# A change to a kernel

A Trainium2 kernel in raw Bass. Each change is traced through the code before it is run; then its result is given, and at the end why.

## The inputs

From the reference program:

~~~python
kernel_name = 'mk_macaron_d2_jaxref_r8_3a67de'
~~~

The reference program's inputs, by name, type and shape:

~~~text
L0_attn_x: float32 [2, 1024, 128]
L0_attn_W_kqv: float32 [384, 128]
L0_attn_W_proj: float32 [128, 128]
L0_attn_q_norm_w: float32 [8]
L0_attn_k_norm_w: float32 [8]
L0_ffn_w_qr: float32 [4, 128]
L0_ffn_w_kvr: float32 [4, 128]
L0_ffn_w_q: float32 [4, 512, 128]
L0_ffn_w_kv: float32 [4, 1024, 128]
L0_ffn_w_out: float32 [4, 128, 512]
L0_ffn_null_kv: float32 [2, 4, 8, 1, 64]
L0_ffn_null_token: float32 [1, 1, 128]
L1_attn_Wq: float32 [128, 128]
L1_attn_Wk: float32 [128, 128]
L1_attn_Wv: float32 [128, 128]
L1_attn_Wp: float32 [128, 128]
L1_attn_bp: float32 [128]
L1_attn_conv_w: float32 [128, 3]
L1_attn_conv_b: float32 [128]
L1_ffn_ln_w: float32 [128]
L1_ffn_Wg: float32 [128, 8]
L1_ffn_bg: float32 [8]
L1_ffn_W1a: float32 [8, 128, 512]
L1_ffn_b1a: float32 [8, 512]
L1_ffn_W1b: float32 [8, 128, 512]
L1_ffn_b1b: float32 [8, 512]
L1_ffn_W2: float32 [8, 512, 128]
L1_ffn_b2: float32 [8, 128]
~~~

## The kernel

This version passes the check below. Parts that the changes do not touch are left out, as marked.

~~~python
from contextlib import ExitStack
import concourse.bass as bass
from concourse import mybir
P, LOG_P = 128, 7
B, T, D = 2, 1024, 128
NT = B * T // P
TB = T // P
HALF = 512
SEG = T // 4
spot = lambda t: (t % 2, 32 * (t % (T // P) // 2) + 16 * (t // (T // P)))
NC = B * T // HALF
G, NQ, NK, FH, FDH = 4, 128, 64, 8, 64
# ... lines 13 to 30 left out
E_, F_ = 8, 512
# ... lines 32 to 38 left out
LOWEST = -3.0e38
C_ID, C_IOTA, C_ROW1, C_SPARE, C_K, C_ISQ, C_ISK, C_I8 = 0, 128, 256, 257, 258, 259, 260, 261
C_MASK, C_COS, C_SIN = 272, 400, 464
C_UPPER, C_N = 528, 656
AW_KQV, AW_PROJ, AW_NW, AW_NWT, AW_N = 0, 384, 512, 528, 530
# ... lines 44 to 52 stand in the diff
    for n in range(NNARROW):
        order.append((HT * NWIDE + n, 1))
        for _ in range(RUNS[n] if n < len(RUNS) else 0):
            order.append((HT * wide, HT))
            wide += 1
    return order
TILES = _tiles()
NTILE = len(TILES)
COLS, PICKS = HT * NWIDE + NNARROW, 2 * NT
# ... lines 62 to 64 left out
RC_NARROW = RC_WIDE + NTILE
RC_HALF = RC_NARROW + NTILE
RC_COL = RC_HALF + NTILE
RC_SPARE = RC_COL + COLS
RC_TOK = RC_SPARE + COLS
RC_MTOK = RC_TOK + PICKS
RC_N = RC_MTOK + PICKS
# ... lines 72 to 77 stand in the diff
by_act = lambda t: t % 2 == 1
KEYS_DVE = (4, 9, 14)
KEYS_ACT = [t for t in range(NT) if t not in KEYS_DVE]
SIGNALS = {
    "ffn": dict(logits=3, L=1, scaled=2, pos=2, posT=2, S=NT, gather=B, XG=B, sigp=2, expsig=2,
                proj=2 * G, T=G, V=G, st_out=16 * 4, st_in=16, ST=4, score=G * B, shifted=G * B, expd=G * B, rsum=G * B,
                prob=G * B - 1, last_prob=1, PTp=G * B, PT=G * B, outp=G * B, o_high=G * B, o_rest=G * B, O=2 * G * B, scat=NT, shares=1, nulls=2, nullk=B,
# ... lines 85 to 91 stand in the diff
    with ctx:
        sems = {}
        kinds = ["ffn", "attn", "ffn", "moe", "lin", "moe"][start:n_sub]
        last = len(kinds) - 1
        def sem(name, i=None):
            if i is not None and name not in _EVERY and name not in _ROOTS and name != "offset":
                name = f"{kinds[i]}_{name}"
            if name not in sems:
                sems[name] = ctx.enter_context(nc.semaphore(name))
            return sems[name]
        def at(name, i, n):
            if name in _EVERY:
                return sem(name), n + i * _EVERY[name]
            if name in _ROOTS:
                return sem(name), n + sum(B if kind in ("attn", "lin") else 1 for kind in kinds[:i])
            if name == "offset":
                return sem(name), n + sum(dict(attn=0, lin=B).get(kind, 1) for kind in kinds[:i])
            before = kinds[:i].count(kinds[i])
            return sem(name, i), n + (before * SIGNALS[kinds[i]][name] if before else 0)
        def x_of(i, c):
            return (sem("x_chunk"), NC * (i - 1) + c + 1) if i else (sem(f"chunk_in{c}"), 16)
        def landed(n, slots):
            return 16 * sum(TILES[m % NTILE][1] for m in range(n % slots, n + 1, slots))
        def sb(name, shape, dt=F32):
            return ctx.enter_context(nc.sbuf_tensor(name, shape, dt))
        X = sb("X", [P, NT, D])
# ... lines 118 to 126 left out
        stats = sb("stats", [P, NT, 6])
# ... lines 128 to 145 left out
        ps = ctx.enter_context(nc.psum_tensor("ps", [P, 8, HALF], F32))
        def carve(sizes, space=None):
            at, views = 0, {}
            carve.at = {}
            space = arena[:, :] if space is None else space
# ... lines 151 to 158 left out
        ident = consts[:, C_ID:C_ID + P]
# ... lines 160 to 166 left out
        S = rounded("S", carve.at["S"], [P, B, TB, SLOTS])
# ... lines 168 to 183 left out
        L, LW, GT, EQ, CE = (v[k] for k in ("L", "LW", "GT", "EQ", "CE"))
# ... lines 185 to 189 left out
        before, whole = L[:, SEG:SEG + P], L[:, SEG + P:SEG + 2 * P]
        whole32 = LW[:, SEG:SEG + 32]
        spread = GT[:, SEG:2 * SEG].rearrange("p (u r) -> p u r", r=32)
        L, LW, GT, EQ, CE = (x[:, 0:SEG] for x in (L, LW, GT, EQ, CE))
# ... lines 194 to 237 left out
        units, nwide, nodd, cwide, codd, cnarrow, step, over_ = (v["expert"][:, E_ * n:E_ * (n + 1)] for n in range(8))
# ... lines 239 to 257 left out
        yf = v["yf"].rearrange("p (t k d) -> p t k d", t=NT, k=2)
# ... lines 259 to 274 left out
        assert sorted((qc, kt) for qc, kts in ORDER for kt in kts) == [(qc, kt) for qc in range(QC) for kt in range(4 * qc + 4)]
# ... lines 276 to 304 left out
        def _(sp):
            for t in range(4):
                sp.dma_start(X[:, 4 * t:4 * t + 4, :], a["x"][:, 4 * t:4 * t + 4, :]).then_inc(sem(f"chunk_in{t}"), 16)
# ... lines 308 to 325 left out
            def attn(i):
                if i:
                    sp.wait_ge(*x_of(i, NC - 1))
                for b in range(B):
                    ts = slice(T * b, T * (b + 1))
# ... lines 331 to 339 left out
                    for hg in range(NHG):
# ... lines 341 to 343 left out
                        for k, dst in enumerate((Qs, Ks)):
                            src = scr[k].rearrange("(h r d) m t -> (r d m) h t", r=2, d=AD)
                            sp.dma_start(dst[:, pair, ts], src[:, pair, ts]).then_inc(sem(stacked(b, hg), i), 16)
                sp.wait_ge(sem("once"), 3)
                unbounded = sp.value_load(flag[0:1, 0:1], min_val=0, max_val=1)
                with sp.If(unbounded > 0):
                    for b in range(B):
                        ts = slice(T * b, T * (b + 1))
                        sp.wait_ge(*at("mx", i, 2 * b + 2))
                        for c in range(3):
                            sp.dma_start(scr_m[c, :, ts], msp[0:AH, c, :]).then_inc(sem("scrm", i), 16)
# ... lines 355 to 359 left out
            def moe(i):
                before = kinds[:i].count("moe")
                if i:
                    sp.wait_ge(*x_of(i, NC - 1))
# ... lines 364 to 371 left out
                for j in range(NTILE):
                    slot = (before * NTILE + j) % WSLOT
                    if j == EARLY:
                        sp.wait_ge(sem(f"xt_in{before * NTILE % XSLOT}"), landed(before * NTILE, XSLOT))
# ... lines 376 to 382 left out
                for c in range(NC):
                    sp.dma_start(yf[:, 4 * c:4 * c + 4].rearrange("p t k d -> p t (k d)"),
                                 yd[HALF * 2 * c:HALF * 2 * (c + 1), :].rearrange("(t p k) d -> p t (k d)", p=P, k=2)
                                 ).then_inc(sem(f"chunk_in{c}"), 16)
# ... lines 387 to 401 left out
            for c in range(NC):
                sp.wait_ge(*x_of(last + 1, c))
                sp.dma_start(out[:, 4 * c:4 * c + 4, :], X[:, 4 * c:4 * c + 4, :]).then_inc(sem("stored"), 16)
            sp.wait_ge(sem("stored"), 16 * NC)
        @block.gpsimd
        def _(pool):
            nc.gpsimd.memset(warm[:, :], 1.0).then_inc(sem("warm"), 1)
            pool.wait_ge(sem("const_in"), 32)
            nc.gpsimd.tensor_scalar(centre, ident, -1.0 / D, None, ALU.add).then_inc(sem("warm"), 1)
            def ffn(i):
                if i == 0:
                    nc.gpsimd.memset(nullvo[:, :, :], 0.0).then_inc(sem("warm"), 1)
                else:
                    pool.wait_ge(*x_of(i, NC - 1))
                for c in range(NC):
                    pool.wait_ge(*at("xn_high", i, 2 * c + 2))
                    ts = slice(4 * c, 4 * c + 4)
# ... lines 419 to 426 left out
                for n, t in enumerate(KEYS_ACT):
# ... lines 428 to 430 left out
                    nc.gpsimd.tensor_tensor(KD[:, n % 8], iota1[:, 0:NK].unsqueeze(1).broadcast_to([P, G, NK]),
                                            posT[:, j, r + G:r + 2 * G].unsqueeze(2).broadcast_to([P, G, NK]),
                                            ALU.subtract).then_inc(sem("kdiff", i), 1)
# ... lines 434 to 439 left out
                nc.gpsimd.tensor_tensor(X[:, :, :], X[:, :, :], Xn[:, :, :], ALU.add).then_inc(sem("nulls", i), 1)
# ... lines 441 to 468 left out
            def lin(i):
                if i:
                    pool.wait_ge(*x_of(i, NC - 1))
# ... lines 472 to 478 left out
            def attn(i):
                if i:
                    pool.wait_ge(*x_of(i, NC - 1))
# ... lines 482 to 496 left out
            def moe(i):
                before = kinds[:i].count("moe")
                def gather(j):
                    slot = (before * NTILE + j) % XSLOT
# ... lines 501 to 509 left out
                nc.gpsimd.tensor_scalar(tsel[:, 0, :], route[:, RC_HALF:RC_HALF + NTILE], over_[:, 0:1], None, ALU.is_ge)
                tiles_of = route[:, RC_WIDE:RC_WIDE + 2 * NTILE].rearrange("p (k j) -> p k j", k=2)
                nc.gpsimd.tensor_tensor(big, tiles_of.unsqueeze(1).broadcast_to([P, E_, 2, NTILE]),
                                        ends_.broadcast_to([P, E_, 2, NTILE]), ALU.subtract).then_inc(sem("passed", i), 1)
# ... lines 514 to 519 left out
                nc.gpsimd.tensor_tensor(tsel[:, 1, :], big[:, 0, 1, :], big[:, 0, 0, :], ALU.subtract).then_inc(sem("passed", i), 1)
# ... lines 521 to 525 left out
                nc.gpsimd.tensor_scalar(tab, big[:, 0, 0, :], float(E_ - 1), 0.0, ALU.min, ALU.add).then_inc(sem("table", i), 1)
# ... lines 527 to 530 left out
                for j in range(NTILE):
                    if j + XSLOT - 1 < NTILE:
                        gather(j + XSLOT - 1)
                    if j == 0:
                        pool.wait_ge(*at("index", i, 2))
                    slot = (before * NTILE + j) % YSLOT
                    pool.wait_ge(*at("y", i, j + 1))
                    col, width = TILES[j]
                    for h in range(width):
# ... lines 540 to 550 stand in the diff
        def _(dve):
            chain = dict(dve_chain=0, maxima_chain=0)
            def link(ins, name="dve_chain"):
# ... lines 554 to 562 stand in the diff
                link(ins)
                if kinds[i] in ("attn", "lin"):
                    if c == 1:
                        variance(i, 0)
                    if c == 2:
                        inverse_root(i, 0)
                        if kinds[i] == "lin":
                            offsets(i, 0)
                            scaled_rows(i, 0)
                    if c == 3:
                        variance(i, 1)
                        if kinds[i] == "lin":
                            inverse_root(i, 1)
                            offsets(i, 1)
                            scaled_rows(i, 1)
                elif c == NC - 1:
                    variance(i, None)
                    inverse_root(i, None)
                    if kinds[i] == "ffn":
                        spread_roots(i)
                    offsets(i, None)
            def tiles(b):
                return range(NT) if b is None else range(TB * b, TB * (b + 1))
            def of_batch(b):
                ts = slice(tiles(b)[0], tiles(b)[-1] + 1)
                return [mv[:, ts, 1]] + [rt[:, k, ts] for k in range(4)]
            def variance(i, b):
                v, var, root, r, w = of_batch(b)
                if kinds[i] == "moe":
# ... lines 592 to 605 left out
                nc.vector.tensor_copy(spread.rearrange("p u (b r) -> p u b r", b=B),
                                      rt[:, 2, :].rearrange("p (b u) -> p u b", b=B).unsqueeze(3).broadcast_to([P, TB, B, 16])
                                      ).then_inc(sem("scaled", i), 1)
            def offsets(i, b):
                ts = slice(tiles(b)[0], tiles(b)[-1] + 1)
# ... lines 611 to 616 stand in the diff
                                                ALU.subtract, ALU.mult).then_inc(sem("xn", i), 1)
            def score_bound():
                dve.wait_ge(sem("smallw_in"), 48)
                link(nc.vector.tensor_tensor(bound[:, 0:AD], attw[:, AW_NW:AW_NW + AD],
                                             attw[:, AW_NW + AD:AW_NW + 2 * AD], ALU.mult))
                link(nc.vector.tensor_reduce(bound[:, AD:AD + 1], bound[:, 0:AD], AX.X, ALU.max,
# ... lines 623 to 628 left out
            def ffn(i):
                if i == 0:
                    dve.wait_ge(sem("const_in"), 32)
                link(nc.vector.tensor_reduce(whole32, ident.rearrange("p (s r) -> p r s", r=32), AX.X, ALU.add))
                four = whole32.unsqueeze(1).broadcast_to([P, 4, 32])
                nc.vector.tensor_copy(whole.rearrange("p (s r) -> p s r", r=32), four)
                nc.vector.tensor_tensor(before.rearrange("p (s r) -> p s r", r=32),
# ... lines 636 to 661 left out
                nc.vector.tensor_reduce(sm[:, 0:1], GT[:, 0:NQ], AX.X, ALU.min)
                link(nc.vector.tensor_reduce(sm[:, 1:2], GT[:, NQ:NQ + NK], AX.X, ALU.min))
# ... lines 664 to 671 left out
                link(nc.vector.tensor_tensor(sm[:, 12:13], consts[:, C_K:C_K + 1], sm[:, 8:9], ALU.subtract))
# ... lines 673 to 697 left out
                        ).then_inc(sem("S", i), 1)
# ... lines 699 to 785 left out
                for c in range(NC):
                    dve.wait_ge(*at("scat", i, 4 * (c + 1)))
                    for j in range(4):
                        summed = ps[:, j, 0:D] if c == 0 else ps[:, (6, 4, 6)[c - 1] + j // 2, 256 * (j % 2):256 * (j % 2) + D]
                        ins = nc.vector.scalar_tensor_tensor(out=X[:, 4 * c + j, :], in0=summed,
                                                             scalar=shares[:, 1, 4 * c + j:4 * c + j + 1],
                                                             in1=X[:, 4 * c + j, :], op0=ALU.mult, op1=ALU.add)
                    ins.then_inc(sem("x_chunk"), 1)
                    dve.wait_ge(*x_of(i + 1, c))
                    if i < last:
                        row_stats(c, i + 1)
            def moe(i):
                before = kinds[:i].count("moe")
# ... lines 799 to 809 left out
                for k in range(2):
                    link(nc.vector.tensor_reduce(top[:, k, :], lg, AX.X, ALU.max))
                    link(nc.vector.tensor_tensor(eq_, lg, wide(top[:, k, :]), ALU.is_equal))
                    link(nc.vector.tensor_tensor(eq_, eq_, backwards, ALU.mult))
                    link(nc.vector.tensor_reduce(rev, eq_, AX.X, ALU.max))
# ... lines 815 to 819 left out
                nc.vector.tensor_tensor(gw[:, 0, :], top[:, 1, :], top[:, 0, :], ALU.subtract).then_inc(sem("pick", i), 1)
# ... lines 821 to 830 left out
                nc.vector.tensor_reduce(nwide, full[:, :, 1::HT], AX.X, ALU.add)
                link(nc.vector.tensor_reduce(units, full, AX.X, ALU.add))
                link(nc.vector.scalar_tensor_tensor(out=nodd, in0=nwide, scalar=-float(HT), in1=units, op0=ALU.mult, op1=ALU.add))
                nc.vector.tensor_tensor_scan(cwide, nwide, nwide, 0.0, ALU.add, ALU.max)
                link(nc.vector.tensor_tensor_scan(codd, nodd, nodd, 0.0, ALU.add, ALU.max))
                link(nc.vector.tensor_scalar(over_, cwide[:, E_ - 1:E_].broadcast_to([P, E_]), -float(NWIDE), 0.0, ALU.add, ALU.max))
# ... lines 837 to 848 stand in the diff
                link(nc.vector.tensor_tensor(re_, re_, lg, ALU.add))
                link(nc.vector.tensor_tensor(q_, oh, re_.unsqueeze(1).broadcast_to([P, 2, NT, E_]), ALU.mult))
                link(nc.vector.tensor_reduce(qv, q_.rearrange("p k t e -> p (k t) e"), AX.X, ALU.add))
                link(nc.vector.tensor_copy(place, qv))
                link(nc.vector.tensor_scalar(col, place, LOG_P, None, ALU.arith_shift_right))
                nc.vector.scalar_tensor_tensor(out=low, in0=col, scalar=-float(P), in1=qv, op0=ALU.mult, op1=ALU.add
# ... lines 855 to 859 left out
                for n in range(PICKS):
# ... lines 861 to 863 left out
                    if n % (PICKS // 4) == PICKS // 4 - 1:
                        ins.then_inc(sem("rows", i), 1)
# ... lines 866 to 876 left out
                def hidden(j):
                    slot, rows = (before * NTILE + j) % WSLOT, P * TILES[j][1]
                    for f in range(FT):
                        k = FT * j + f
                        dve.wait_ge(*at("silu", i, k + 1))
                        nc.vector.scalar_tensor_tensor(out=hT[:, j % 2, f, 0:rows], in0=ps[:, 3 + k % 3, 0:rows],
                                                       scalar=raw[:, slot, EW_BB + f:EW_BB + f + 1], in1=sl[:, k % 3, 0:rows],
                                                       op0=ALU.add, op1=ALU.mult).then_inc(sem("h", i), 1)
                def rows_out(j):
                    n = before * NTILE + j
# ... lines 887 to 894 left out
                    dve.wait_ge(*at("down", i, j + 1))
# ... lines 896 to 898 left out
                    nc.vector.tensor_tensor(y, ps[:, 7 if j == NTILE - 1 else 6, 0:P * width].rearrange("p (h d) -> p h d", h=width),
                                            raw[:, wslot, EW_B2:EW_B2 + D].unsqueeze(1).broadcast_to([P, width, D]), ALU.add
                                            ).then_inc(sem("sum", i), 1)
                    dve.wait_ge(*at("sum", i, j + 1))
                    nc.vector.tensor_tensor(y, y, wt[:, 2, 0:width].unsqueeze(2).broadcast_to([P, width, D]),
                                            ALU.mult).then_inc(sem("y", i), 1)
                for j in range(NTILE + 1):
                    if j < NTILE:
                        hidden(j)
# ... lines 908 to 916 stand in the diff
            def lin(i):
                def local(b):
                    ts = slice(T * b, T * (b + 1))
                    dve.wait_ge(*at("xT", i, 2 * b + 2))
                    link(nc.vector.tensor_scalar(loc[:, ts], XT[:, ts], linc[:, LC_CW + 1:LC_CW + 2], linc[:, LC_CB:LC_CB + 1],
# ... lines 922 to 940 left out
                for c in range(NC):
                    dve.wait_ge(*at("qexp", i, c + 1))
                    sl_ = slice(HALF * c, HALF * (c + 1))
# ... lines 944 to 964 left out
                for c in range(NC):
                    dve.wait_ge(*at("lproj", i, c + 1))
                    xs = X[:, 4 * c:4 * c + 4, :]
                    nc.vector.tensor_tensor(xs, xs, ps[:, c, :].rearrange("p (t d) -> p t d", t=4), ALU.add
                                            ).then_inc(sem("x_chunk"), 1)
                    dve.wait_ge(*x_of(i + 1, c))
                    if i < last:
                        row_stats(c, i + 1)
            def attn(i):
                dve.wait_ge(sem("smallw_in"), 48)
                def square_sums(t):
                    dve.wait_ge(*at("sq", i, t + 1))
                    nc.vector.tensor_reduce(ss[:, t, :], sq[:, t % 2, :].rearrange("p (h d) -> p h d", d=AD),
                                            AX.X, ALU.add).then_inc(sem("ss", i), 1)
# ... lines 979 to 1008 left out
                def rest_of(n):
                    parts, ts, k = parts_of(n)
# ... lines 1011 to 1014 left out
                    nc.vector.scalar_tensor_tensor(out=rest[:, n % 2, :], in0=ps[:, n % 4, :],
                                                   scalar=attw[:, AW_NWT + k:AW_NWT + k + 1], in1=parts[:, 0, ts],
                                                   op0=ALU.mult, op1=ALU.subtract).then_inc(sem("rest", i), 1)
                def third_part(n):
                    parts, ts, k = parts_of(n)
# ... lines 1020 to 1053 left out
                def row_maxima(b):
# ... lines 1055 to 1073 left out
                    link(nc.vector.tensor_tensor(mrest[0:AH, :], two, msp[0:AH, 0, :], ALU.subtract), "maxima_chain")
                    link(nc.vector.tensor_copy(msp[0:AH, 1, :], mrest[0:AH, :]), "maxima_chain")
                    nc.vector.tensor_tensor(msp[0:AH, 2, :], mrest[0:AH, :], msp[0:AH, 1, :], ALU.subtract
# ... lines 1077 to 1083 left out
                def add_projected(c):
                    dve.wait_ge(*at("aproj", i, c + 1))
                    xs = X[:, 4 * c:4 * c + 4, :]
                    nc.vector.tensor_tensor(xs, xs, ps[:, AP_BANK[c], :].rearrange("p (t d) -> p t d", t=4), ALU.add
                                            ).then_inc(sem("x_chunk"), 1)
                    dve.wait_ge(*x_of(i + 1, c))
                    if i < last:
                        row_stats(c, i + 1)
# ... lines 1092 to 1110 left out
            for c in range(NC):
                dve.wait_ge(sem(f"chunk_in{c}"), 16)
                row_stats(c, 0)
            dve.wait_ge(sem("const_in"), 32)
            nc.vector.tensor_copy(identb[:, :], ident).then_inc(sem("once"), 1)
            nc.vector.tensor_copy(upper[:, :], consts[:, C_UPPER:C_UPPER + P])
            for i, kind in enumerate(kinds):
                {"ffn": ffn, "moe": moe, "lin": lin, "attn": attn}[kind](i)
        @block.scalar
        def _(act):
# ... lines 1121 to 1124 left out
            def roots(i, b):
                ts = slice(0, NT) if b is None else slice(TB * b, TB * (b + 1))
                act.wait_ge(*at("var", i, (b or 0) + 1))
                nc.scalar.activation(rt[:, 1, ts], rt[:, 0, ts], ACT.Sqrt).then_inc(sem("std", i), 1)
            def transposed(i, c):
                act.wait_ge(*at("xnTp", i, c + 1))
                ts = slice(HALF * c, HALF * (c + 1))
                nc.scalar.activation(XT[:, ts], ps[:, c, :], ACT.Copy).then_inc(sem("xT", i), 1)
# ... lines 1133 to 1138 stand in the diff
                nc.scalar.activation(wg, wg, ACT.Copy, scale=moec[:, MC_LNW:MC_LNW + 1]).then_inc(sem("centred"), 1)
                act.wait_ge(sem("centre"), 2)
                nc.scalar.activation(attw[:, AW_KQV:AW_KQV + 3 * D], ps[:, 6, 0:3 * D], ACT.Copy).then_inc(sem("centred"), 1)
                act.wait_ge(sem("centre"), 3)
                nc.scalar.activation(wg, ps[:, 7, 0:E_], ACT.Copy).then_inc(sem("centred"), 1)
            def ffn(i):
                preload(ACT.Sqrt)
                for c in range(NC):
                    if i == 0 and c == 1:
                        act.wait_ge(sem("centre"), 1)
                        nc.scalar.activation(wrc[:, :], ps[:, 6, 0:48], ACT.Copy).then_inc(sem("centred"), 1)
# ... lines 1150 to 1155 left out
                nc.scalar.activation(GT[0:64], ps[0:64, 6, 0:SEG], ACT.Copy)
                act.wait_ge(*at("logits", i, 2))
                nc.scalar.activation(GT[64:96], ps[64:96, 4, 0:SEG], ACT.Copy)
                nc.scalar.activation(GT[96:128], ps[96:128, 5, 0:SEG], ACT.Copy).then_inc(sem("L", i), 1)
                act.wait_ge(*at("offset", i, 1))
                def folded(n):
                    act.wait_ge(sem("folds"), n + 1)
                    bank = 2 * (n % 2)
                    nc.scalar.activation((wqk, wvo)[n // G][:, n % G].rearrange("p (e r) d -> p r e d", r=2),
                                         ps[:, bank:bank + 2, :].rearrange("p r (e d) -> p r e d", e=ET), ACT.Copy
                                         ).then_inc(sem("folded"), 1)
                for c in range(NC):
# ... lines 1168 to 1171 left out
                    nc.scalar.activation(XnP[0][:, 4 * c:4 * c + 4], Xn[:, 4 * c:4 * c + 4], ACT.Copy
# ... lines 1173 to 1175 left out
                if i == 0:
# ... lines 1177 to 1180 left out
                    nc.scalar.activation(nullqk[:, :], ps[:, 7, 64:64 + G * FH], ACT.Copy).then_inc(sem("folded"), 1)
                    act.wait_ge(sem("folds"), 2 * G + 2)
                    act.wait_ge(sem("warm"), 3)
                    nc.scalar.activation(nullvo[0:FH].rearrange("p g d -> p (g d)"), ps[0:FH, 0, :], ACT.Copy
# ... lines 1185 to 1197 left out
                for b in range(B):
                    act.wait_ge(*at("gather", i, b + 1))
                    nc.scalar.activation(XQ[:, b, :], ps[:, 2 * b, :], ACT.Copy)
                    nc.scalar.activation(XK[:, :, b, :], ps[:, 2 * b + 1, 0:G * NK].rearrange("p (g k) -> p g k", g=G),
                                         ACT.Copy).then_inc(sem("XG", i), 1)
# ... lines 1203 to 1227 left out
                def evac_PT(n):
# ... lines 1229 to 1234 left out
                    nc.scalar.activation(PTn[0:FH, n % 2, :], ps[0:FH, 5, 0:NQ], ACT.Copy).then_inc(sem("PT", i), 1)
# ... lines 1236 to 1247 left out
            def attn(i):
# ... lines 1249 to 1269 left out
                def part(p_, n):
# ... lines 1271 to 1276 left out
                    else:
                        act.wait_ge(*at("rest", i, n + 1))
                        nc.scalar.activation(dst, rest[:, n % 2, :], ACT.Copy).then_inc(sem("part2", i), 1)
# ... lines 1280 to 1306 left out
            def moe(i):
                before = kinds[:i].count("moe")
# ... lines 1309 to 1335 left out
                def rows_in(j):
# ... lines 1337 to 1339 left out
                    rows = P * TILES[j][1]
                    nc.scalar.activation(xTt[:, j % 2, 0:rows], ps[:, 7, 0:rows], ACT.Copy, scale=moec[:, MC_LNW:MC_LNW + 1]
                                         ).then_inc(sem("xt", i), 1)
                rows_in(0)
                for j in range(NTILE):
                    slot, n = (before * NTILE + j) % WSLOT, (before * NTILE + j) // WSLOT
                    act.wait_ge(sem(f"w_in{slot}"), 16 * (n + 1))
                    for f in range(FT):
                        k = FT * j + f
                        act.wait_ge(*at("up", i, k + 1))
                        if k >= 3:
                            act.wait_ge(*at("h", i, k - 2))
                        rows = P * TILES[j][1]
                        nc.scalar.activation(sl[:, k % 3, 0:rows], ps[:, k % 3, 0:rows], ACT.Silu,
# ... lines 1354 to 1368 stand in the diff
                        act.wait_ge(*at("lk", i, c - 1))
                    nc.scalar.activation(e2[:, c % 2], four(c, 4)[:, :, 0:D], ACT.Exp)
                    nc.scalar.activation(lV[:, 4 * c:4 * c + 4, 0:D], four(c, 4)[:, :, D:2 * D], ACT.Copy)
                    nc.scalar.activation(r2_[:, c % 2], four(c, 4)[:, :, 0:D], ACT.Relu).then_inc(sem("krelu", i), 1)
                normal_batch(0)
# ... lines 1374 to 1387 left out
                for c in range(NC):
# ... lines 1389 to 1391 left out
                    nc.scalar.activation(AT[:, c % 2], ps[:, 4 + 2 * (c % 2), :], ACT.Copy).then_inc(sem("AT", i), 1)
            for i, kind in enumerate(kinds):
                {"ffn": ffn, "moe": moe, "lin": lin, "attn": attn}[kind](i)
        @block.tensor
        def _(pe):
            mm = nc.tensor.matmul
            def transpose_chunk(i, c):
                rows = Xn if kinds[i] == "lin" else X
                if kinds[i] == "lin":
                    pe.wait_ge(*at("xn", i, 2 * c + 2))
                    pe.wait_ge(*at("xn_act", i, 2 * c + 2))
                else:
                    pe.wait_ge(*x_of(i, c))
                for t in range(4):
                    ins = nc.tensor.transpose(ps[:, c, P * t:P * (t + 1)], rows[:, 4 * c + t, :], ident)
                ins.then_inc(sem("xnTp", i), 1)
            def keep_busy(bank, n):
                for _ in range(n):
                    mm(ps[:, bank, 0:P], ident, ident, start=True, stop=True)
            def normalising(i, n):
                if i:
                    pe.wait_ge(*x_of(i, NC - 1))
                keep_busy(7, n)
            def ffn(i):
                of_row = (wrc[:, 16:48], wrc[:, 0:32])
                def logits(bank, q, b):
                    return mm(ps[32 * q:32 * q + 32, bank, 0:SEG], of_row[b], XT[:, T * b + SEG * q:T * b + SEG * (q + 1)],
                              start=(b == 0), stop=(b == B - 1))
                for c in range(NC):
                    transpose_chunk(i, c)
                    if i == 0 and c == 0:
                        pe.wait_ge(sem("warm"), 2)
                        mm(ps[:, 6, 0:48], centre, wr[:, :], start=True, stop=True).then_inc(sem("centre"), 1)
# ... lines 1425 to 1444 left out
                def fold(n):
# ... lines 1446 to 1452 left out
                    for e in range(ET):
                        for r in range(2):
                            rows = slice(64 * r, 64 * r + 64)
# ... lines 1456 to 1458 left out
                if i == 0:
# ... lines 1460 to 1469 left out
                    mm(ps[:, 7, 0:E_], centre, moec[:, MC_WG:MC_WG + E_], start=True, stop=True).then_inc(sem("centre"), 1)
# ... lines 1471 to 1479 left out
                mm(ps[:, 5, SEG + 2:SEG + 4], before, sm[:, 4:6], start=True, stop=True).then_inc(sem("posT", i), 1)
# ... lines 1481 to 1503 left out
                for b in range(B):
                    for j in range(TB):
# ... lines 1506 to 1509 left out
                        pe.wait_ge(*at("Sk", i, sum(m <= t for m in KEYS_ACT)))
# ... lines 1511 to 1617 left out
                pe.wait_ge(*x_of(i + 1, 1))
                chunk(3, 6)
            def attn(i):
# ... lines 1621 to 1703 left out
                def pv(s_):
# ... lines 1705 to 1711 left out
                    if 0 in kts and u - 2 in ADD_AT:
                        pe.wait_ge(*x_of(i + 1, ADD_AT.index(u - 2)))
# ... lines 1714 to 1746 left out
            def moe(i):
                before = kinds[:i].count("moe")
# ... lines 1749 to 1763 left out
                mm(ps[:, 6, 0:(NT + 1) * E_], upper[:, :], Mb[:, :, :], start=True, stop=False)
                for t in range(NT):
                    ins = mm(ps[:, 6, E_ * (t + 1):E_ * (NT + 1)], ones[:, :], Mb[:, t:t + 1, :].broadcast_to([P, NT - t, E_]),
                             start=False, stop=t == NT - 1)
                ins.then_inc(sem("rank", i), 1)
                keep_busy(0, 24)
                pe.wait_ge(*at("columns", i, 2))
                for n in range(PICKS):
                    if n % (PICKS // 4) == 0:
                        pe.wait_ge(*at("rows", i, n // (PICKS // 4) + 1))
                        pe.wait_ge(*at("act_rows", i, sum(m < n + PICKS // 4 for m in PICK_ACT)))
                    k = n // NT
                    ins = mm(ps[:, 5, COLS * k:COLS * (k + 1)], Af[:, n, :], Ef[:, n, :], start=n % NT == 0, stop=n % NT == NT - 1)
                ins.then_inc(sem("rank", i), 1)
                pe.wait_ge(*at("index", i, 1))
                keep_busy(0, 12)
                def rows_in(j):
                    slot = (before * NTILE + j) % XSLOT
                    pe.wait_ge(sem(f"xt_in{slot}"), landed(before * NTILE + j, XSLOT))
                    if j:
                        pe.wait_ge(*at("xt", i, j))
                    for h in range(TILES[j][1]):
                        ins = nc.tensor.transpose(ps[:, 7, P * h:P * (h + 1)], xt[:, slot, h, 0:D], ident)
                    ins.then_inc(sem("xtp", i), 1)
                def up(j):
                    slot, n = (before * NTILE + j) % WSLOT, (before * NTILE + j) // WSLOT
                    rows = P * TILES[j][1]
                    pe.wait_ge(sem(f"w_in{slot}"), 16 * (n + 1))
                    pe.wait_ge(*at("xt", i, j + 1))
                    for f in range(FT):
# ... lines 1794 to 1796 left out
                        for bank, w in ((k % 3, EW_A), (3 + k % 3, EW_B)):
                            ins = mm(ps[:, bank, 0:rows], raw[:, slot, w + P * f:w + P * (f + 1)], xTt[:, j % 2, 0:rows],
                                     start=True, stop=True)
                        ins.then_inc(sem("up", i), 1)
                def down(j):
                    slot = (before * NTILE + j) % WSLOT
                    pe.wait_ge(*at("h", i, FT * (j + 1)))
                    bank = 7 if j == NTILE - 1 else 6
                    if j and bank == 6:
                        pe.wait_ge(*at("y", i, j))
                    for h in range(TILES[j][1]):
                        for f in range(FT):
                            ins = mm(ps[:, bank, D * h:D * (h + 1)], hT[:, j % 2, f, P * h:P * (h + 1)],
                                     raw[:, slot, EW_2 + D * f:EW_2 + D * (f + 1)], start=(f == 0), stop=(f == FT - 1))
                    ins.then_inc(sem("down", i), 1)
                rows_in(0)
                for j in range(NTILE + 1):
                    if j < NTILE:
                        up(j)
                    if j + 1 < NTILE:
# ... lines 1817 to 1822 stand in the diff
                keep_busy(7, 9)
                pe.wait_ge(sem("smallw_in"), 48)
                for c in range(NC + 1):
                    if c < NC:
                        transpose_chunk(i, c)
                    if not c:
                        continue
# ... lines 1830 to 1832 left out
                    for t in range(4):
                        ins = mm(four(c - 1, 4)[:, t, :], XT[:, P * (4 * c - 4 + t):P * (4 * c - 3 + t)],
                                 linc[:, LC_WKV:LC_WKV + 2 * D], start=True, stop=True)
                    ins.then_inc(sem("lkvp", i), 1)
                for c in range(NC):
                    mm(ps[:, c, :], linc[:, LC_WQ:LC_WQ + D], XT[:, HALF * c:HALF * (c + 1)], start=True, stop=True
# ... lines 1839 to 1841 left out
                for b in range(B):
                    for j in range(TB):
# ... lines 1844 to 1846 left out
                        ins = mm(ps[:, 6 + b, 0:D + 1], lK[:, t, :], lV[:, t, :], start=(j == 0), stop=(j == TB - 1))
                    ins.then_inc(sem("state", i), 1)
                pe.wait_ge(*at("local", i, B))
                for c in range(NC):
                    pe.wait_ge(*at("lq", i, c + 1))
                    for t in range(4):
                        mm(ps[:, c, P * t:P * (t + 1)], loc[:, P * (4 * c + t):P * (4 * c + t + 1)],
                           linc[:, LC_WP:LC_WP + D], start=t == 0, stop=False)
                def turned_back(c):
                    pe.wait_ge(*at("A", i, c + 1))
                    for t in range(4):
                        ins = nc.tensor.transpose(ps[:, 4 + 2 * (c % 2), P * t:P * (t + 1)], A[:, 4 * c + t, :], ident)
                    ins.then_inc(sem("ATp", i), 1)
                def projected(c):
                    pe.wait_ge(*at("AT", i, c + 1))
                    for t in range(4):
                        ins = mm(ps[:, c, P * t:P * (t + 1)], AT[:, c % 2, P * t:P * (t + 1)],
                                 linc[:, LC_WP:LC_WP + D], start=False, stop=t == 3)
                    ins.then_inc(sem("lproj", i), 1)
                for c in range(NC):
# ... lines 1867 to 1871 left out
                    for t in range(4):
                        ins = mm(numer(c)[:, t // 2, t % 2, :], lqT[:, P * (4 * c + t):P * (4 * c + t + 1)], KV[:, c // 2, :],
# ... lines 1874 to 1907 left out
def _layout(np, **i):
# ... lines 1909 to 1951 left out
    for h in range(FH):
        rows = slice(FDH * (h % 2), FDH * (h % 2 + 1))
# ... lines 1954 to 1998 left out
~~~

## The check

Each version is built for the chip and then run in the instruction-level simulator with its race detector on. The run must end, and the outputs must be finite and agree with the reference within bounds. A version can fail by a data race, a semaphore race, a deadlock, NaN or inf, wrong values, a read of memory that it has not written, or a refusal by the build. The simulator fills memory that was never written with NaN and refuses most reads of bytes that still belong to an earlier tile. The race detector takes semaphore waits and drains, with what follows from them, as order. Queue order serves between TensorE's matmuls and transposes, except in the row-tile case below; on another engine it does not order a compute instruction's write after an earlier compute instruction's read, whatever the distance. It also counts as data races, when nothing orders them, two engines on one PSUM bank and 32-partition quadrant, reads included; two matmuls from different row tiles of one tiling mode into one bank and quadrant; and two Pool instructions in which different Q7 cores both read or both write the same 16 partitions, the cores being counted from each operand's start partition. A wait on an engine's compute instruction covers its earlier compute instructions. Most reads of SBUF or PSUM bytes last written under another tensor's name are refused, padding included.

## Change 1, to the kernel above

~~~diff
--- before.py
+++ after.py
@@ -44,9 +44,9 @@
 MC_LNW, MC_BG, MC_WG, MC_N = 0, 1, 9, 17
 TS, ROWS = 256, B * T
 HT, MAXT = TS // P, ROWS // P
-NWIDE, NNARROW = ROWS * 2 // TS, E_
-assert (2 * ROWS - E_) // P + E_ <= HT * NWIDE + NNARROW - 1
-RUNS = (16, 0, 0, 0, 0, 0, 0)
+NWIDE, NNARROW = ROWS * 2 // TS, E_ - 1
+assert (2 * ROWS - E_) // P + E_ <= HT * NWIDE + NNARROW
+RUNS = (16, 0, 0, 0, 0, 0)
 assert sum(RUNS) == NWIDE and len(RUNS) == NNARROW - 1
 def _tiles():
     wide, order = 0, []
@@ -72,6 +72,7 @@
 EW_A, EW_B, EW_2, EW_BA, EW_BB, EW_B2, EW = 0, 512, 1024, 1536, 1540, 1544, 1672
 PICK_ACT = tuple(n for n in range(PICKS) if n % 16 in (5, 6, 7, 14, 15))
 WSLOT, XSLOT, YSLOT, EARLY = 6, 6, 3, 2
+SUMMED = ((1, 2, 3), (2, 3))
 LC_WQ, LC_WKV, LC_WP, LC_BP, LC_CW, LC_CB, LC_MASK, LC_HEADS, LC_N = 0, 128, 384, 512, 640, 643, 644, 772, 788
 _EVERY = dict(xnTp=NC, xT=NC)
 _ROOTS = ("var", "std", "rstd")
@@ -85,7 +86,7 @@
                 xn_high=2 * NC, xn_parts=NC, posTs=1, kdiff=len(KEYS_ACT), kabs=len(KEYS_ACT), Sk=len(KEYS_ACT), sig=2),
     "moe": dict(gatep=1, pick=2, rank=2, columns=2, distance=len(PICK_ACT), act_rows=len(PICK_ACT), rows=4, index=2, counts=1, passed=8, expgap=2, mix=1, table=1,
                 stored_rows=16 * NC, xtp=NTILE, xt=NTILE, up=NTILE * FT, silu=NTILE * FT, h=NTILE * FT,
-                down=NTILE, sum=NTILE, y=NTILE, ysum=NC),
+                down=NTILE, sum=NTILE, y=NTILE, ysum=NC - 1),
 }
 def build(nc, a, out, n_sub, start=0):
     ctx = ExitStack()
@@ -540,11 +541,6 @@
                         nc.gpsimd.indirect_dma_start(
                             out=yd, out_offset=bass.IndirectOffsetOnAxis(ap=dest[:, col + h:col + h + 1], axis=0),
                             in_=y_[:, slot, h, :], in_offset=None).then_inc(sem(f"y_out{slot}"), 16)
-                for c in range(NC):
-                    ts = slice(4 * c, 4 * c + 4)
-                    pool.wait_ge(sem(f"chunk_in{c}"), 16 * (before + 2))
-                    nc.gpsimd.tensor_tensor(yf[:, ts, 0, :], yf[:, ts, 0, :], yf[:, ts, 1, :], ALU.add
-                                            ).then_inc(sem("ysum", i), 1)
             for i, kind in enumerate(kinds):
                 {"ffn": ffn, "lin": lin, "attn": attn, "moe": moe}[kind](i)
         @block.vector
@@ -554,9 +550,10 @@
                 chain[name] += 1
                 ins.then_inc(sem(name), 1)
                 dve.wait_ge(sem(name), chain[name])
-            def row_stats(c, i):
+            def row_stats(c, i, rows=None):
+                rows = X[:, 4 * c:4 * c + 4, :] if rows is None else rows
                 for t in range(4 * c, 4 * c + 4):
-                    ins = nc.vector.bn_stats(stats[:, t, :], X[:, t, :])
+                    ins = nc.vector.bn_stats(stats[:, t, :], rows[:, t - 4 * c, :])
                 link(ins)
                 for t in range(4 * c, 4 * c + 4):
                     ins = nc.vector.bn_aggr(mv[:, t, :], stats[:, t, :])
@@ -611,6 +608,7 @@
                 nc.vector.scalar_tensor_tensor(out=rt[:, 3, ts], in0=mv[:, ts, 0], scalar=-1.0, in1=rt[:, 2, ts],
                                                op0=ALU.mult, op1=ALU.mult).then_inc(sem("offset", i), 1)
             def scaled_rows(i, b):
+                dve.wait_ge(*x_of(i, 2 * b + 1))
                 for t in tiles(b):
                     if not by_act(t):
                         nc.vector.tensor_scalar(Xn[:, t, :], X[:, t, :], mv[:, t, 0:1], rt[:, 2, t:t + 1],
@@ -837,12 +835,13 @@
                 nc.vector.scalar_tensor_tensor(out=cnarrow, in0=over_, scalar=float(HT), in1=codd, op0=ALU.mult, op1=ALU.add
                                                ).then_inc(sem("counts", i), 1)
                 dve.wait_ge(*at("counts", i, 1))
-                nc.vector.tensor_tensor(step, cnarrow, nodd, ALU.subtract)
+                nc.vector.tensor_tensor(units, cnarrow, nodd, ALU.subtract)
                 link(nc.vector.tensor_tensor(first, cwide, nwide, ALU.subtract))
-                link(nc.vector.scalar_tensor_tensor(out=step, in0=cwide, scalar=-float(HT), in1=step, op0=ALU.mult, op1=ALU.add))
+                link(nc.vector.scalar_tensor_tensor(out=step, in0=cwide, scalar=-float(HT), in1=units, op0=ALU.mult, op1=ALU.add))
                 nc.vector.tensor_scalar(step, step, float(P), float(NWIDE * TS), ALU.mult, ALU.add)
                 link(nc.vector.scalar_tensor_tensor(out=re_, in0=over(first, NT), scalar=float(TS), in1=rank_,
                                                     op0=ALU.mult, op1=ALU.add))
+                nc.vector.scalar_tensor_tensor(out=step, in0=units, scalar=float(NNARROW), in1=step, op0=ALU.is_lt, op1=ALU.mult)
                 link(nc.vector.scalar_tensor_tensor(out=lg, in0=over(cwide, NT), scalar=float(TS), in1=re_,
                                                     op0=ALU.mult, op1=ALU.is_le))
                 link(nc.vector.tensor_tensor(lg, lg, over(step, NT), ALU.mult))
@@ -908,9 +907,15 @@
                     if j:
                         rows_out(j - 1)
                 for c in range(NC):
-                    dve.wait_ge(*at("ysum", i, c + 1))
+                    if c in SUMMED[before]:
+                        if i < last:
+                            dve.wait_ge(*at("ysum", i, c))
+                            row_stats(c, i + 1, ps[:, c, :].rearrange("p (t d) -> p t d", t=4))
+                        continue
                     x_chunk = X[:, 4 * c:4 * c + 4, :]
-                    nc.vector.tensor_tensor(x_chunk, x_chunk, yf[:, 4 * c:4 * c + 4, 0, :], ALU.add).then_inc(sem("x_chunk"), 1)
+                    dve.wait_ge(sem(f"chunk_in{c}"), 16 * (before + 2))
+                    link(nc.vector.tensor_tensor(x_chunk, x_chunk, yf[:, 4 * c:4 * c + 4, 0, :], ALU.add))
+                    nc.vector.tensor_tensor(x_chunk, x_chunk, yf[:, 4 * c:4 * c + 4, 1, :], ALU.add).then_inc(sem("x_chunk"), 1)
                     dve.wait_ge(*x_of(i + 1, c))
                     if i < last:
                         row_stats(c, i + 1)
@@ -1133,6 +1138,11 @@
             def normal_row(t):
                 return nc.scalar.activation(Xn[:, t, :], X[:, t, :], ACT.Identity, scale=rt[:, 2, t:t + 1],
                                             bias=rt[:, 3, t:t + 1])
+            def summed(i, c):
+                act.wait_ge(*at("ysum", i, c))
+                act.wait_ge(*x_of(i + 1, c - 1))
+                nc.scalar.activation(X[:, 4 * c:4 * c + 4, :].rearrange("p t d -> p (t d)"), ps[:, c, :], ACT.Copy
+                                     ).then_inc(sem("x_chunk"), 1)
             def centred_weights():
                 act.wait_ge(sem("smallw_in"), 48)
                 wg = moec[:, MC_WG:MC_WG + E_]
@@ -1354,15 +1364,25 @@
                                              bias=raw[:, slot, EW_BA + f:EW_BA + f + 1]).then_inc(sem("silu", i), 1)
                     if j + 1 < NTILE:
                         rows_in(j + 1)
+                if i == last:
+                    for c in SUMMED[before]:
+                        summed(i, c)
+                else:
+                    summed(i, 1)
             def lin(i):
                 act.wait_ge(sem("smallw_in"), 48)
                 preload(ACT.Sqrt)
                 def normal_batch(b):
                     roots(i, b)
+                    if b == 0 and kinds[i - 1] == "moe":
+                        summed(i - 1, 2)
                     act.wait_ge(*at("offset", i, b + 1))
+                    act.wait_ge(*x_of(i, 2 * b + 1))
                     for t in range(TB * b, TB * (b + 1)):
                         if by_act(t):
                             normal_row(t).then_inc(sem("xn_act", i), 1)
+                    if b == 0 and kinds[i - 1] == "moe":
+                        summed(i - 1, 3)
                 def keys_values(c):
                     act.wait_ge(*at("lkvp", i, c + 1))
                     if c >= 2:
@@ -1817,6 +1837,16 @@
                         rows_in(j + 1)
                     if j:
                         down(j - 1)
+                for c in SUMMED[before]:
+                    mm(ps[:, c, :], ident, X[:, 4 * c:4 * c + 4, :], start=True, stop=False)
+                keep_busy(0, 18 + 4 * before)
+                told = 0
+                for c in SUMMED[before]:
+                    pe.wait_ge(sem(f"chunk_in{c}"), 16 * (before + 2))
+                    mm(ps[:, c, :], ident, yf[:, 4 * c:4 * c + 4, 0, :], start=False, stop=False)
+                    mm(ps[:, c, :], ident, yf[:, 4 * c:4 * c + 4, 1, :], start=False, stop=True
+                       ).then_inc(sem("ysum", i), c - told)
+                    told = c
             def lin(i):
                 if i:
                     pe.wait_ge(*x_of(i, 1))
~~~

### Trace

1. Hunks in order.
- Constants: `NNARROW` 8 to 7, `RUNS` one shorter; NTILE 24 to 23, COLS 40 to 39.
- `SUMMED = ((1, 2, 3), (2, 3))`; `SIGNALS["moe"]["ysum"]` 4 to 3.
- Pool moe: the `yf` add, its `chunk_in` waits and its `ysum` increments go.
- `row_stats` takes `rows`; `scaled_rows` waits `x_of(i, 2b+1)`.
- DVE routing: `units` holds the narrow start; `step` is masked by `is_lt`.
- DVE moe tail: summed chunks read `ps[:, c]`; other chunks add both `yf` halves.
- ACT: new `summed` copies `ps[:, c]` to `X` and increments `x_chunk`; called in moe and lin.
- PE moe tail: identity matmuls into banks 1 to 3, `keep_busy(0, ...)`, `ysum`.

2. Asserts. ROWS = 2048, HT = 2, NWIDE = 16. (4096 − 8)//128 + 8 = 39 and HT·NWIDE + NNARROW = 39, so 39 <= 39 holds. `sum(RUNS)` = 16, `len(RUNS)` = 6 = NNARROW − 1. TILES is (32,1), 16 wide tiles, six narrow tiles: 23 in all, the last one narrow. Buffers shrink. Operands: `bn_stats` reads PSUM on DVE, ACT reads PSUM, matmuls write 512 fp32 columns, one bank each. All are legal.

3. `ysum` counts. Kinds are ffn, attn, ffn, moe(3), lin(4), moe(5). At i=3 `c - told` gives 1,1,1: values 1,2,3. At i=5 it gives 2,1: values 5,6. `at("ysum", 5, c)` = c + 3 = 5, 6, and these match. The jump 3 to 5 has no waiter at 4. One engine increments.

4. `x_chunk` at i=3, base `NC*(i-1)+c+1`: `x_of(4,c)` = 13,14,15,16. DVE gives 13 (c=0). ACT `summed(3,1)` waits `x_of(4,0)` = 13 and gives 14; `summed(3,2)` waits 14; `summed(3,3)` waits 15. At i=5 DVE gives 21, waits 21, gives 22; ACT waits `x_of(6,1)` = 22, gives 23, waits 23, gives 24. Can two increments meet one wait? Each incrementer first waits for the previous value, so the chain is strict.

5. Cycle? ACT `normal_batch(0)` runs `roots(4,0)`, which needs `variance(4,0)` in DVE `row_stats(1)`; that needs only `ysum` 1. `summed(3,2)` needs `ysum` 2 and 14. ACT then waits `offset`, from DVE `row_stats(2)`, which needs `std` and 14 in `scaled_rows(4,0)`. `summed(3,3)` gives 16 without waiting for batch 1, and DVE's `scaled_rows(4,1)` waits 16. The call of `normal_batch(1)` is left out. The printed waits form no cycle.

6. PE seeding. `mm(ps[:, c, :], ident, X[...], start=True, stop=False)` follows `down(22)`, which begins `pe.wait_ge(*at("h", i, FT * (j + 1)))`. That covers DVE's reads of banks 3 to 5. Each `h` follows `dve.wait_ge(*at("silu", i, k + 1))`, so ACT's reads of banks 0 to 2 are covered too. `keep_busy(0)` clears bits only in bank 0, and the groups sit in banks 1 to 3. The `yf` reads wait `chunk_in{c}` at `16 * (before + 2)`, the value the removed Pool block used. PE's read of `X` precedes ACT's write through `ysum`. These accesses are ordered.

7. Who reads bank 1 after `ysum` reaches 1 at i=3? DVE:
`dve.wait_ge(*at("ysum", i, c))`
`row_stats(c, i + 1, ps[:, c, :].rearrange("p (t d) -> p t d", t=4))`
so four `bn_stats` read `ps[:, 1]` on all 128 partitions. ACT, `summed(i, 1)`:
`act.wait_ge(*at("ysum", i, c))`
`act.wait_ge(*x_of(i + 1, c - 1))`
then the Copy reads `ps[:, 1, :]`.
Is ACT ordered after DVE's read? Value 13 comes from DVE's c=0 add, which precedes `row_stats(0)` and `row_stats(1)` in DVE's stream. It says nothing about the later `bn_stats` on bank 1. The `link` semaphore is waited on by DVE alone.
Is DVE ordered after ACT's copy? The `continue` skips `dve.wait_ge(*x_of(i + 1, c))`. Between the c=0 wait for 13 and the bank 1 read, DVE runs `row_stats(0, 4)`: for "lin" with c=0 it has only two `link`s. No wait on ACT appears. The tail loop and `summed` are printed whole.
The Trainium skill, "PSUM — Partial Sum Buffer", states that two engines on one bank and quadrant collide, a ScalarE read with a VectorE read included. The check counts that pair as a data race. Both readers are released by the same PE increment and nothing orders them.

8. Bank 2. ACT's `summed(3,2)` follows `roots(4,0)`, whose `var` wait covers DVE through `row_stats(1)` only. DVE's `bn_stats` on `ps[:, 2]` comes after that and waits `ysum` 2 alone; its wait on `std` comes later, and `std` precedes the copy in any case. A second unordered pair.

9. Bank 3. `summed(3,3)` follows the `offset` wait, which covers DVE through `offsets(4,0)`. DVE's read of `ps[:, 3]` follows `scaled_rows(4,0)`, whose wait is 14, not 16. Third unordered pair. At i=5 `i < last` is false, DVE reads no summed bank, and ACT reads alone.

10. PE reuse in lin. `transpose_chunk(4, c)` overwrites `ps[:, c]` after `xn` and `xn_act` at 2c+2. For c=2 those come from batch 1 rows, after both readers of bank 2; for c=1 they follow `row_stats(1)` and `summed(3,1)`. `X` reads in `scaled_rows` and `normal_row` now wait 14 and 16. This closes.

11. Routing ops. `nc.vector.tensor_scalar(step, step, ...)` has no link of its own, and the linked `re_` op after it covers it. The new masked write of `step` is covered by the link on the `lg` op before `over(step, NT)` is read. `units` was last read by the linked `nodd` op, so the overwrite is ordered on DVE. Any other readers of `units` are left out. Values: `units` = `cnarrow - nodd` can reach 7 only when narrow columns are full; the mask zeroes `step` there. Whether every pick still lands in a valid column depends on lines that are left out. A wrong value here could show at the final comparison.

12. Weighing. The build constraints, semaphore counts and wait cycles close. The DVE and ACT reads of PSUM bank 1 at the end of the first moe layer are unordered on every schedule, since the detector goes by waits, and banks 2 and 3 repeat the fault. It is met in mid-run, before any value comparison, so it ranks above the possible routing error. The forecast is a data race, a PSUM bank conflict between `bn_stats` and the `summed` copy.

Verdict before the run: it fails with a data race (chance of passing: 7 in 100).

### Result

The version failed with a data race.

~~~text
PsumBankConflict: PSUM bank conflict (core 0): Activation READ(ps) and the earlier DVE READ(ps) both use PSUM bank 1, partitions 0-31, and nothing orders them: the earlier instruction is DVE instruction #963 and engine Activation is only synchronized with DVE instructions through #951.
Prior Instruction I-4902 : DVE BNStats out=[dt.float32@stats_set+42:[[96, 128], [1, 6]]] in=[dt.float32@ps_set+896:[[4096, 128], [1, 128]]]  update:S[dve_chain]++1
Current Instruction I-7061 : ACT Activation wait:S[x_chunk]>=13 out=[dt.float32@X_set+512:[[2048, 128], [1, 512]]] in=[dt.float32@ps_set+512:[[4096, 128], [1, 512]], 0, 1, 0] func=ActivationFunctionType.Copy  update:S[x_chunk]++1
~~~

## Trying a fix

Step 7 found this fault. The prior read is the fourth `BNStats` of bank 1 (`ps_set+896`, #963, `dve_chain`); the current one is ACT's `Copy`, waiting `x_chunk` >= 13 and synchronized only through #951. Steps 8 and 9 name banks 2 and 3; all need a wait covering DVE's reads.

~~~diff
--- before.py
+++ after.py
@@ -87,5 +87,5 @@
     "moe": dict(gatep=1, pick=2, rank=2, columns=2, distance=len(PICK_ACT), act_rows=len(PICK_ACT), rows=4, index=2, counts=1, passed=8, expgap=2, mix=1, table=1,
                 stored_rows=16 * NC, xtp=NTILE, xt=NTILE, up=NTILE * FT, silu=NTILE * FT, h=NTILE * FT,
-                down=NTILE, sum=NTILE, y=NTILE, ysum=NC - 1),
+                down=NTILE, sum=NTILE, y=NTILE, ysum=NC - 1, ystat=NC - 1),
 }
 def build(nc, a, out, n_sub, start=0):
@@ -552,8 +552,13 @@
                 dve.wait_ge(sem(name), chain[name])
             def row_stats(c, i, rows=None):
-                rows = X[:, 4 * c:4 * c + 4, :] if rows is None else rows
+                from_x = rows is None
+                rows = X[:, 4 * c:4 * c + 4, :] if from_x else rows
                 for t in range(4 * c, 4 * c + 4):
                     ins = nc.vector.bn_stats(stats[:, t, :], rows[:, t - 4 * c, :])
-                link(ins)
+                if from_x:
+                    link(ins)
+                else:
+                    ins.then_inc(sem("ystat", i - 1), 1)
+                    dve.wait_ge(*at("ystat", i - 1, c))
                 for t in range(4 * c, 4 * c + 4):
                     ins = nc.vector.bn_aggr(mv[:, t, :], stats[:, t, :])
@@ -1141,4 +1146,6 @@
             def summed(i, c):
                 act.wait_ge(*at("ysum", i, c))
+                if i < last:
+                    act.wait_ge(*at("ystat", i, c))
                 act.wait_ge(*x_of(i + 1, c - 1))
                 nc.scalar.activation(X[:, 4 * c:4 * c + 4, :].rearrange("p t d -> p (t d)"), ps[:, c, :], ACT.Copy
~~~

The last `bn_stats` on banks 1, 2 and 3 raises `ystat` to 1, 2 and 3, and each `summed` copy waits for its value, so all three pairs are ordered. DVE waits for the same value before `bn_aggr`. DVE reaches each increment using only ACT work that precedes the matching copy, so no cycle arises. One more semaphore is needed. The routing mask and any left-out readers remain the main risk, now that the first conflict no longer hides them. Chance of passing: 77 in 100.

The patched version passed the check.

The run confirms that `ystat` orders each pair, in the simulator only; the patched version was not run on a chip. It cures the fault and gives up the overlap of DVE's and ACT's reads of one bank. The try said that all three pairs need a wait covering DVE's reads; a DVE wait that covers ACT's copy, placed before the `bn_stats`, would order a pair as well. The forecast's order rests partly on `inverse_root`, left out. The `ystat=NC - 1` entry goes unused here. The wait for `c` fits `(1, 2, 3)` and would need another count for a later moe layer that is not last.

## Why change 1 failed

The rule that decides it comes from the message and from the Trainium skill, "PSUM — Partial Sum Buffer": two engines may not use one bank and quadrant at once, even for two reads. That page measures this pair on trn2 raising `PSUM_COLLISION`, with colliding readers mostly getting wrong data, so the hazard is real on a chip when the reads overlap. Before the change these sums stayed in SBUF: DVE added `yf` to `X` and read `X` itself.

The trace in hindsight. Step 7 decided it: the bank, the wait value and the skipped `x_chunk` wait all hold.

Steps 5 and 8 took DVE's wait on `std` from `inverse_root`, whose body is left out, and step 5 relied on `variance`, mostly left out. Steps 5 and 11 said where lines were missing.

The patched version leaves the routing lines, the constants and the PE seeding as the change wrote them. Its pass settles step 11's doubt about wrong values and bears out steps 2, 3 and 6, for these inputs in the simulator only. The bank 2 and 3 pairs of steps 8 and 9 were never reported by a run, and no run tested their order without the new waits.

To carry over. When a change lets a second engine read a PSUM bank straight after the matmul's semaphore, check that one reader waits, directly or through other waits, on the increment of a compute instruction or drain that the other's engine issues at or after its read of that bank. A shared wait on the producer orders neither reader against the other.
